# Reordered hand-over from the first FFN to the attention stage, across the Pool, Scalar, Vector and Tensor streams

A Trainium2 kernel in raw Bass, reviewed for correctness before it was run.

## The reference

~~~python
import numpy as np
import jax
import jax.numpy as jnp
def _softmax(x, axis=-1):
    return jax.nn.softmax(x, axis=axis)
def _gelu(x):
    return jax.nn.gelu(x, approximate=True)
def _silu(x):
    return jax.nn.silu(x)
def _sigmoid(x):
    return jax.nn.sigmoid(x)
def _layernorm(x, axis=-1, eps=1e-05):
    m = jnp.mean(x, axis=axis, keepdims=True)
    v = jnp.var(x, axis=axis, keepdims=True)
    return (x - m) / jnp.sqrt(v + eps)
def _scatter_add(tgt, idx, src, axis=0):
    return tgt.at[idx].add(src)
def _segment_sum(src, seg, n):
    return jax.ops.segment_sum(src, seg, n)
kernel_name = 'mk_macaron_d1_jaxref_r4_c71fda'
def setup_inputs(seed: int=0):
    np.random.seed(seed)
    _w = jnp.asarray
    def _L0_attn_setup():
        import jax, jax.numpy as jnp
        import numpy as np
        D_MODEL = 256
        key = jax.random.key(seed)
        kx, kq, kk, kv, ko = jax.random.split(key, 5)
        s = 1.0 / np.sqrt(D_MODEL)
        return {'x': jax.random.normal(kx, (4, 1024, D_MODEL), dtype=jnp.float32), 'W_q': jax.random.normal(kq, (D_MODEL, D_MODEL), dtype=jnp.float32) * s, 'W_k': jax.random.normal(kk, (D_MODEL, D_MODEL), dtype=jnp.float32) * s, 'W_v': jax.random.normal(kv, (D_MODEL, D_MODEL), dtype=jnp.float32) * s, 'W_o': jax.random.normal(ko, (D_MODEL, D_MODEL), dtype=jnp.float32) * s}
    _L0_attn_in = _L0_attn_setup()
    def _L0_ffn_setup():
        import jax, jax.numpy as jnp
        import numpy as np
        B, S, H, FF, E = (4, 1024, 256, 1024, 8)
        EPS = 1e-05
        key = jax.random.key(seed)
        ks = jax.random.split(key, 8)
        std = 0.02
        return {'x': jax.random.normal(ks[0], (B, S, H), jnp.float32), 'norm_weight': jnp.ones((H,), jnp.float32), 'router_w': jax.random.normal(ks[1], (E, H), jnp.float32) * std, 'router_b': jnp.zeros((E,), jnp.float32), 'fc1_w': jax.random.normal(ks[2], (E, FF, H), jnp.float32) * std, 'fc1_b': jnp.zeros((E, FF), jnp.float32), 'fc2_w': jax.random.normal(ks[3], (E, H, FF), jnp.float32) * std, 'fc2_b': jnp.zeros((E, H), jnp.float32)}
    _L0_ffn_in = _L0_ffn_setup()
    _d = {'L0_attn_x': _L0_attn_in['x'], 'L0_attn_W_q': _L0_attn_in['W_q'], 'L0_attn_W_k': _L0_attn_in['W_k'], 'L0_attn_W_v': _L0_attn_in['W_v'], 'L0_attn_W_o': _L0_attn_in['W_o'], 'L0_ffn_norm_weight': _L0_ffn_in['norm_weight'], 'L0_ffn_router_w': _L0_ffn_in['router_w'], 'L0_ffn_router_b': _L0_ffn_in['router_b'], 'L0_ffn_fc1_w': _L0_ffn_in['fc1_w'], 'L0_ffn_fc1_b': _L0_ffn_in['fc1_b'], 'L0_ffn_fc2_w': _L0_ffn_in['fc2_w'], 'L0_ffn_fc2_b': _L0_ffn_in['fc2_b']}
    _x0 = _d['L0_attn_x']
    _d['L0_attn_x'] = jax.random.normal(jax.random.fold_in(jax.random.key(seed), 1), (32, 512, 256), dtype=_x0.dtype)
    del _x0
    return _d
def reference(L0_attn_x, L0_attn_W_q, L0_attn_W_k, L0_attn_W_v, L0_attn_W_o, L0_ffn_norm_weight, L0_ffn_router_w, L0_ffn_router_b, L0_ffn_fc1_w, L0_ffn_fc1_b, L0_ffn_fc2_w, L0_ffn_fc2_b):
    def _L0_attn_ref(x, W_q, W_k, W_v, W_o):
        import jax, jax.numpy as jnp
        import numpy as np
        D_MODEL = 256
        B, T, D = x.shape
        q = jnp.einsum('btd,ed->bte', x, W_q)
        k = jnp.einsum('btd,ed->bte', x, W_k)
        v = jnp.einsum('btd,ed->bte', x, W_v)
        scale = 1.0 / jnp.sqrt(jnp.asarray(D, x.dtype))
        scores = jnp.einsum('bqd,bkd->bqk', q, k) * scale
        causal = jnp.tril(jnp.ones((T, T), dtype=bool))
        scores = jnp.where(causal, scores, -jnp.inf)
        att = jax.nn.softmax(scores, axis=-1)
        y = jnp.einsum('bqk,bkd->bqd', att, v)
        out = jnp.einsum('btd,ed->bte', y, W_o)
        return out
    def _L0_ffn_ref(x, norm_weight, router_w, router_b, fc1_w, fc1_b, fc2_w, fc2_b):
        import jax, jax.numpy as jnp
        import numpy as np
        B, S, H, FF, E = (4, 1024, 256, 1024, 8)
        EPS = 1e-05
        b, s, h = x.shape
        T = b * s
        e = router_w.shape[0]
        cap = T // e
        x_flat = x.reshape(T, h)
        xn = x_flat * jax.lax.rsqrt(jnp.mean(x_flat * x_flat, axis=-1, keepdims=True) + EPS) * norm_weight
        logits = xn @ router_w.T + router_b
        probs = jax.nn.softmax(logits, axis=-1)
        gates, idx = jax.lax.top_k(probs.T, cap)
        xe = xn[idx]
        hmid = jnp.einsum('ech,efh->ecf', xe, fc1_w) + fc1_b[:, None, :]
        hmid = jax.nn.gelu(hmid, approximate=False)
        ye = jnp.einsum('ecf,ehf->ech', hmid, fc2_w) + fc2_b[:, None, :]
        flat_idx = idx.reshape(-1)
        weighted = (ye * gates[..., None]).reshape(-1, h)
        out = jnp.zeros((T, h), x.dtype).at[flat_idx].add(weighted)
        gate_sums = jnp.zeros((T, 1), x.dtype).at[flat_idx].add(gates.reshape(-1, 1))
        out = out / jnp.maximum(gate_sums, 1e-09)
        return out.reshape(b, s, h)
    x = L0_attn_x
    x = x + 0.5 * _L0_ffn_ref(_layernorm(x, axis=-1), L0_ffn_norm_weight, L0_ffn_router_w, L0_ffn_router_b, L0_ffn_fc1_w, L0_ffn_fc1_b, L0_ffn_fc2_w, L0_ffn_fc2_b)
    x = x + _L0_attn_ref(_layernorm(x, axis=-1), L0_attn_W_q, L0_attn_W_k, L0_attn_W_v, L0_attn_W_o)
    x = x + 0.5 * _L0_ffn_ref(_layernorm(x, axis=-1), L0_ffn_norm_weight, L0_ffn_router_w, L0_ffn_router_b, L0_ffn_fc1_w, L0_ffn_fc1_b, L0_ffn_fc2_w, L0_ffn_fc2_b)
    return x
_drawn_inputs = setup_inputs
def setup_inputs(seed=0):
    import zlib
    import numpy as np
    out = dict(_drawn_inputs(seed))
    spreads = {'L0_ffn_norm_weight': (1.0, 0.2),
     'L0_ffn_router_b': (0.0, 0.525),
     'L0_ffn_fc1_b': (0.0, 0.276),
     'L0_ffn_fc2_b': (0.0, 0.1)}
    factors = {}
    for name, (base, spread) in spreads.items():
        noise = np.random.default_rng([zlib.crc32(name.encode()), seed]).standard_normal(out[name].shape)
        drawn = base * np.exp(spread * noise) if base else spread * noise
        out[name] = jnp.asarray(drawn.astype(out[name].dtype))
    for name, factor in factors.items():
        out[name] = (out[name] * factor).astype(out[name].dtype)
    return out
~~~

## The kernel before

This version passed the check below.

Parts that the change does not touch are left out, as marked.

~~~python
from contextlib import ExitStack
import concourse.bass as bass
from concourse import mybir
from concourse.alu_op_type import AluOpType as ALU
F32 = mybir.dt.float32
F16 = mybir.dt.float16
BF16 = mybir.dt.bfloat16
I32 = mybir.dt.int32
U32 = mybir.dt.uint32
U8 = mybir.dt.uint8
I16 = mybir.dt.int16
ACT = mybir.ActivationFunctionType
AX = mybir.AxisListType
class Steps:
    def __init__(self, engine, sem):
        self.engine, self.sem, self.n = engine, sem, 0
    def done(self, instruction):
        instruction.then_inc(self.sem, 1)
        self.n = self.n + 1
    def sync(self):
        self.engine.wait_ge(self.sem, self.n)
    def link(self, instruction):
# ... lines 23 to 27 left out
def macaron(nc, x, wq, wk, wv, wo, wo_t, norm_w, router_t, router_b, fc1_t, fc1_b, fc2_t, fc2_b, out):
    P = 128
    B, S, D = x.shape
    T = B * S
    NE, _, FF = fc1_t.shape
    CAP = T // NE
    NT = T // P
    KD = D // P
    KF = FF // P
    TG = S // P
    NG = T // S
    NC = CAP // S
    SLOTS = CAP // P
    FC1 = (2, 3, 7)
    EPS = 1e-5
    WS = 64.0
    HS = 16.0
    YS = WS * HS
    SCORE = 1.0 / (D ** 0.5 * WS)
    BITS = 30
    ROUNDS = ((BITS - 16) // 2, 4, 4)
    SEARCH = sum(ROUNDS)
    OPENS = (0, ROUNDS[0], ROUNDS[0] + ROUNDS[1])
    UNITS = [4.0 ** (n - 1 - i) for n in ROUNDS for i in range(n)]
    MARK = 1024.0
    KEYS = T * NE // P
    SHARE = KEYS * 9 // 16
    HF = 4
    PER = P // NE
    RING = 4
    WIDE = 8
    LEAD = 7
    assert KD == 2 and TG == 4 and NC == 4 and PER * NE == P and NT == P
    xf = x.rearrange("b s d -> (b s) d")
    outf = out.rearrange("b s d -> (b s) d")
    x1_d = nc.dram_tensor("x1_d", [T, D], F32).ap()
    z_d = nc.dram_tensor("z_d", [T, D], F32).ap()
    gate_d = nc.dram_tensor("gate_d", [NE * T, 1], F32).ap()
# ... lines 66 to 70 left out
    with ctx:
        def sb(name, shape, dt, stack=ctx):
            return stack.enter_context(nc.sbuf_tensor(name, shape, dt))
        def sem(name):
            return ctx.enter_context(nc.semaphore(name))
# ... lines 76 to 100 left out
        nw = sb("nw", [P, KD], F32)
        nws = sb("nws", [P, KD], F32)
        rb = sb("rb", [P, NE], F32)
        b1 = sb("b1", [P, NE, KF], F32)
        warm = sb("warm", [P, 1], F32)
        rw = sb("rw", [P, KD, NE], F32)
        rws = sb("rws", [P, KD, NE], F32)
# ... lines 108 to 208 left out
        ps = [ctx.enter_context(nc.psum_tensor(f"ps{i}", [P, 2, 512], F32)) for i in range(4)]
# ... lines 210 to 265 left out
        DEPTH = 6
        EARLY = 3
        FINAL = NC * NE
# ... lines 269 to 274 left out
        ENGINES = 5
# ... lines 276 to 279 left out
        def _(sp):
# ... lines 281 to 312 left out
            def ffn_loads(layer):
                N0, E0 = layer * NC * NE, layer * NE
                LAST = NC * NE
# ... lines 316 to 337 left out
                w2_in(E0 + 1)
                for m in range(1, LAST):
                    n, ahead = N0 + m, (N0 + m) // NC + 2
                    if 3 <= m + 1 < LAST:
                        columns(n + 1)
                    if ahead < E0 + NE:
# ... lines 344 to 368 left out
            ffn_loads(0)
            for g in range(EARLY):
                final_rows(sp, g)
                x_in(g)
                if g > 0:
                    turned_rows(g - 1)
            final_rows(sp, EARLY)
            x_in(EARLY)
            x_in(EARLY + 1)
            for c in range(EARLY, NG + DEPTH):
                att_turn(c)
            for u in range(2):
# ... lines 381 to 386 left out
        def _(pool):
# ... lines 388 to 452 left out
            def ffn_rows(layer, rows, acc):
                N0, E0 = layer * NC * NE, layer * NE
                LAST = NC * NE
                def gather(n):
                    E, c = divmod(n, NC)
                    pool.wait_ge(s_idx, n + 1)
                    wait(pool, s_xsl, TG * (n - 1))
                    pool.sem_inc(s_passed[0], 1)
                    for t in range(TG):
                        k = TG * c + t
                        landed = s_first[t] if n == N0 else s_xe[n % 2]
                        pool.indirect_dma_start(xe[:, n % 2, t, :], None, rows,
                                                bass.IndirectOffsetOnAxis(ap=tok[:, E % 3, k:k + 1].bitcast(U32), axis=0)).then_inc(landed, 16)
                def weights(n):
                    E, c = divmod(n, NC)
                    pool.wait_ge(s_idx, n + 1)
                    wait(pool, s_ys, TG * NC * (E - 2))
                    pool.sem_inc(s_passed[0], 1)
                    for t in range(TG):
                        k = TG * c + t
                        pool.indirect_dma_start(weight[:, E % 3, k:k + 1], None, gate_d,
                                                bass.IndirectOffsetOnAxis(ap=gate_at[:, E % 3, k:k + 1].bitcast(U32), axis=0)).then_inc(s_weight[c], 16)
                def scatter(n, t0=0, t1=TG):
                    E, c = divmod(n, NC)
                    for t in range(t0, t1):
                        k = TG * c + t
                        if t == 0 or n >= N0 + LAST - 2:
                            pool.wait_ge(s_ys, TG * (n + 1) if n < N0 + LAST - 2 else TG * n + t + 1)
                            pool.sem_inc(s_passed[0], 1)
                        pool.indirect_dma_start(acc, bass.IndirectOffsetOnAxis(ap=tok[:, E % 3, k:k + 1].bitcast(U32), axis=0),
                                                ys[:, n % 2, t, :], None, compute_op=ALU.add).then_inc(s_sc[n % 2], 16)
                gather(N0)
                gather(N0 + 1)
                gather(N0 + 2)
                gate_sums(layer)
                gather(N0 + 3)
                gates(layer)
                pool.wait_ge(s_gate_d, 16 * (layer + 1))
                weights(N0)
                weights(N0 + 1)
                pool.wait_ge(s_copy, 16)
                for m in range(2, LAST + 1):
                    if m + 2 < LAST:
                        gather(N0 + m + 2)
                    if m < LAST:
                        weights(N0 + m)
                    if layer == 0 and m >= LAST - 1:
                        scatter(m - 1, 0, 2)
                        row_low(m - (LAST - 1))
                        scatter(m - 1, 2, TG)
                        first_factors(m - (LAST - 1) + 1)
                    else:
                        for n in scattered(m):
                            scatter(N0 + n)
                    if layer == 0 and m == LAST - 2:
                        first_factors(0)
            def row_low(z):
                pool.wait_ge(s_zrh, z + 1)
                pool.tensor_tensor(zr[:, :, 1, :], zz[:, z % 2], zr[:, :, 0, :], ALU.subtract).then_inc(s_zrl, 1)
            def first_factors(c):
                pool.wait_ge(s_mv, c + (NG // 2 + 1))
                wait(pool, s_z, c + (NG - 1))
                wait(pool, s_lge, c + (NG - WIDE + 1))
                row_factors(c % 2, 1, c % WIDE, sigma[:, c % WIDE:c % WIDE + 1, :]).then_inc(s_scale, 1)
            ffn_rows(0, z_d, x1_d)
            def second_logits(n):
                pool.wait_ge(s_scale2, n + 1)
                rows = slice(n * TG, (n + 1) * TG)
                steps.link(pool.tensor_tensor(logits[:, rows, :], x2[:, n % 2, :, D:D + NE],
                                              zs[:, WIDE + n % 2, :].unsqueeze(2).broadcast_to([P, TG, NE]), ALU.mult))
                pool.tensor_tensor(logits[:, rows, :], logits[:, rows, :], rb[:, :].unsqueeze(1).broadcast_to([P, TG, NE]),
                                   ALU.add).then_inc(s_fin, 1)
            def att_turn(c):
                z, r = c - 1, c - 5
                if on(r):
                    pool.wait_ge(s_mv2, r + 1)
                    wait(pool, s_z2, r - 1)
                    wait(pool, s_fin, r - 1)
                    row_factors(2 + r % 2, 1, WIDE + r % 2).then_inc(s_scale2, 1)
                    second_logits(r)
                if on(z):
                    row_low(z)
                if on(c):
                    first_factors(c)
            for c in range(EARLY, NG + DEPTH):
                att_turn(c)
            stage_end(pool, 2)
            ffn_rows(1, z_d, outf)
            for u in range(2):
                pool.wait_ge(s_sc[u], 16 * TG * NC * NE)
            pool.sem_inc(s_phase, 1)
            pool.wait_ge(s_phase, ENGINES * 3)
        @block.scalar
        def _(act):
            steps = Steps(act, s_act)
            def copy(dst, src, **kw):
                return act.activation(dst, src, ACT.Copy, **kw)
            act.wait_ge(s_small, 16 * 4)
            steps.link(copy(nws[:, :], nw[:, :], scale=WS))
            for k in range(KD):
                steps.link(copy(rws[:, k, :], rw[:, k, :], scale=nws[:, k:k + 1]))
                steps.link(copy(rw_h[:, k, :], rws[:, k, :]))
            copy(nbias[:, 0:1], nws[:, 0:1]).then_inc(s_split, 1)
            def attention_weights():
                act.wait_ge(s_gm, 1)
# ... lines 558 to 587 left out
            def route(layer):
                act.wait_ge(s_route, 3 * layer + 1)
                act.activation(logits[:, :, :], logits[:, :, :], ACT.Exp).then_inc(s_exp, 1)
                act.wait_ge(s_top, layer + 1)
                octets = flat(ps[1][:, :, :]).bitcast(U8).rearrange("p (n four) -> p n four", four=4)
# ... lines 593 to 609 left out
            def rows(dst, src, at, zat, part):
                for t in part:
                    last = act.activation(dst[:, t, :], src[:, t, 0:D], ACT.Identity, bias=zb[:, at, t:t + 1], scale=zs[:, zat, t:t + 1])
                return last
            def z_rows(z, half):
                if half == 0:
                    act.wait_ge(s_scale, z + (NG // 2 + 1))
                    wait(act, s_zrl, z - 1)
                    rows(zz[:, z % 2], xa[:, z % WIDE], z % 2, z % WIDE, (0, 1))
                else:
                    rows(zz[:, z % 2], xa[:, z % WIDE], z % 2, z % WIDE, (2, 3)).then_inc(s_z, 1)
            def z_high(z):
                act.wait_ge(s_z, z + (NG + 1))
                wait(act, s_zc, 16 * TG * z)
                copy(zr[:, :, 0, :], zz[:, z % 2]).then_inc(s_zrh, 1)
            def ffn(layer):
                N0, E0 = layer * NC * NE, layer * NE
                LAST = NC * NE
# ... lines 628 to 645 left out
                def w1_hi(E, k):
                    if k == 0:
                        act.wait_ge(s_w1d, 16 * (E + 1))
                        wait(act, s_h, KF * NC * (E - 1))
                    copy(w1_h[:, E % 2, k, :], w1_st[:, k, :], scale=nws[:, k:k + 1]).then_inc(s_w1h, 1)
                def w2_hi(E, h):
                    if h == 0:
                        act.wait_ge(s_w2d, 16 * (E + 1))
                        wait(act, s_y, TG * NC * (E - 1))
                    part = slice(h * KF // 4, (h + 1) * KF // 4)
                    copy(w2_h[:, E % 2, part, :], w2_st[:, part, :], scale=WS).then_inc(s_w2h, 1)
                def y_out(n, t):
                    E, c = divmod(n, NC)
                    k = TG * c + t
                    if t == 0:
                        act.wait_ge(s_weight[c], 16 * TG * (E + 1))
                        wait(act, s_sc[n % 2], 16 * TG * (n // 2))
                    act.wait_ge(s_yb, TG * n + t + 1)
                    copy(ys[:, n % 2, t, :], yb[:, n % 2, t, :], scale=weight[:, E % 3, k:k + 1]).then_inc(s_ys, 1)
                act.activation(warm[:, :], nws[:, 0:1], ACT.Gelu)
                for k in range(KD):
                    w1_hi(E0, k)
                for h in range(4):
                    w2_hi(E0, h)
                rows_hi(N0)
                for m in range(LAST + 1):
                    n = N0 + m
                    ahead, c = n // NC + 1, n % NC
                    for t in range(TG):
                        if m < LAST:
                            gelu(n, 2 * t)
                            gelu(n, 2 * t + 1)
                        for done, block in scaled(m, t):
                            y_out(N0 + done, block)
                        if t == 0 and m + 1 < LAST:
                            rows_hi(n + 1)
                        if ahead < E0 + NE:
                            if c == 1 and t % 2 == 1:
                                w1_hi(ahead, t // 2)
                            if c == 2:
                                w2_hi(ahead, t)
                        if layer == 0 and m >= LAST - 1:
                            if t in (0, 1):
                                z_rows(m - (LAST - 1), t)
                            if t == 2:
                                z_high(m - (LAST - 1))
            route(0)
            ffn(0)
            def hi_half(ready, n, dst, done, k):
                act.wait_ge(ready, KD * n + (k + 1))
                copy(dst[:, k, :], bank(4 + k)).then_inc(done, 1)
            def v_hi(n, h):
                act.wait_ge(s_v, KD * n + (h + 1))
                copy(v_h[:, n % 2, 2 * h:2 * h + 2, 0:D], bank(4 + h).rearrange("p (t d) -> p t d", d=D)).then_inc(s_vh, 1)
            def v_router_hi(n):
                act.wait_ge(s_zrw, n + 1)
                wait(act, s_o, TG * (n - 1))
                products = bank(7)[:, 0:2 * TG * NE].rearrange("p (t two e) -> p t two e", two=2, e=NE)
                copy(v_h[:, n % 2, :, D:D + NE], products[:, :, 1, :]).then_inc(s_vrh, 1)
            def pth(a, q):
                act.wait_ge(s_ptp, TG * a + (q + 1))
                wait(act, s_o, TG * a + (q - 1))
                copy(pt_h[:, q % 2, 0:P * (q + 1)], bank(6 + q % 2)[:, 0:P * (q + 1)]).then_inc(s_pth, 1)
            def att_turn(c):
                z, f, a, r = c - 1, c - 3, c - 4, c - 5
                def exponent(q):
                    act.wait_ge(s_max, TG * a + (q + 1))
                    wait(act, s_ptp, TG * (a - 1) + (q + 1))
                    if q == 0:
                        wait(act, s_x2, TG * (a - 1))
                    act.activation(pr[:, q, 0:P * (q + 1)], bank(q)[:, 0:P * (q + 1)], ACT.Exp,
                                   bias=nbias[:, q:q + 1], scale=SCORE, accum_out=rsum[:, a % 2, q:q + 1]).then_inc(s_prob, 1)
                if on(a):
                    v_router_hi(a)
                    exponent(0)
                    exponent(1)
                    exponent(2)
                    pth(a, 0)
                    pth(a, 1)
                    exponent(3)
                if on(f):
                    hi_half(s_u, f, u_h, s_uh, 0)
                if c == EARLY:
                    hi_half(s_u, f, u_h, s_uh, 1)
                if on(z):
                    z_rows(z, 0)
                if on(f) and c > EARLY:
                    hi_half(s_u, f, u_h, s_uh, 1)
                if on(a):
                    pth(a, 2)
                    pth(a, 3)
                if on(z):
                    z_rows(z, 1)
                if on(f):
                    v_hi(f, 0)
                if on(z):
                    z_high(z)
                if on(r):
                    act.wait_ge(s_scale2, r + 1)
                    wait(act, s_zst[r % 2], 16 * (NG // 2) + 16 * (r // 2))
                    rows(z2[:, r % 2], x2[:, r % 2], 2 + r % 2, WIDE + r % 2, (0, 1))
                if on(f):
                    v_hi(f, 1)
                if on(r):
                    rows(z2[:, r % 2], x2[:, r % 2], 2 + r % 2, WIDE + r % 2, (2, 3)).then_inc(s_z2, 1)
            for c in range(EARLY, NG + DEPTH):
                att_turn(c)
            stage_end(act, 2)
            route(1)
            ffn(1)
            stage_end(act, 3)
        @block.vector
        def _(dve):
            steps = Steps(dve, s_dve)
            link = steps.link
            def bc_j(ap):
                return ap.unsqueeze(2).broadcast_to([P, NE, P])
            dve.wait_ge(s_const, 1)
            dve.wait_ge(s_split, 1)
            link(dve.tensor_scalar(apart[:, :], apart[:, :], NE - 1, None, ALU.bitwise_and))
            link(dve.tensor_scalar(same_one[:, :], apart[:, :], 0.0, None, ALU.is_equal))
            link(dve.tensor_scalar(same_two[:, :], same_one[:, :], 2.0, None, ALU.mult))
            link(dve.tensor_scalar(same_neg[:, :], same_one[:, :], -1.0, None, ALU.mult))
            for k in range(KD):
                link(dve.tensor_tensor(rw_l[:, k, :], rws[:, k, :], rw_h[:, k, :], ALU.subtract))
            def attention_weights():
                dve.wait_ge(s_gmh, 1)
                for n, (lo, hi) in enumerate(((g_l, g_h), (m_l, m_h))):
                    for k in range(KD):
                        last = dve.scalar_tensor_tensor(lo[:, k, :], bank(4 + n)[:, k * D:(k + 1) * D], WS, hi[:, k, :],
                                                        ALU.mult, ALU.subtract)
                last.then_inc(s_rrd, 1)
            def router_columns(step):
                dve.wait_ge(s_rr, step)
                if step == 1:
                    for k in range(KD):
                        last = dve.scalar_tensor_tensor(r16[:, k, 0, :], bank(4)[:, 0:NE], -1.0 / D, rws[:, k, :], ALU.mult, ALU.add)
                elif step == 2:
                    last = dve.tensor_copy(wo_r[:, :, :], bank(4)[:, NE:NE + KD * NE].rearrange("p (k e) -> p k e", k=KD))
                else:
                    link(dve.tensor_copy(r16[:, :, 1, :], bank(4)[:, 4 * NE:4 * NE + KD * NE].rearrange("p (k e) -> p k e", k=KD)))
                    link(dve.tensor_copy(r16_h[:, :, :, :], r16[:, :, :, :]))
                    last = dve.tensor_tensor(r16_l[:, :, :, :], r16[:, :, :, :], r16_h[:, :, :, :], ALU.subtract)
# ... lines 789 to 961 left out
            def count_slots(e, E, q):
# ... lines 963 to 978 left out
                dve.tensor_scalar(gate_at[:, E % 3, part], tok_f[:, part], first_row[:, e, :], None, ALU.add).then_inc(s_idx, 1)
            def first_stats(c):
                dve.wait_ge(s_in[c % WIDE], 16 * (NG // WIDE + c // WIDE + 1))
                wait(dve, s_scale, c + (NG // 2 - 1))
                stats(xa[:, c % WIDE], c % 2).then_inc(s_mv, 1)
            def ffn(layer):
                N0, E0 = layer * NC * NE, layer * NE
                LAST = NC * NE
# ... lines 987 to 994 left out
                def w1_lo(E, k):
                    dve.wait_ge(s_w1h, KD * E + k + 1)
                    dve.scalar_tensor_tensor(w1_l[:, E % 2, k, :], w1_st[:, k, :], nws[:, k:k + 1], w1_h[:, E % 2, k, :],
                                             ALU.mult, ALU.subtract).then_inc(s_w1, 1)
                def b2_rows(E):
                    dve.wait_ge(s_b2d, 16 * (E + 1))
                    dve.tensor_scalar(b2_now[:, E % 2], b2_st[:, :], YS, None, ALU.mult).then_inc(s_b2, 1)
                def y_bias(n, t):
                    dve.wait_ge(s_y, TG * n + t + 1)
                    wait(dve, s_ys, TG * (n - 2) + t + 1)
                    if n % NC == 0 and t == 0:
                        dve.wait_ge(s_b2, n // NC + 1)
                    dve.tensor_tensor(yb[:, n % 2, t, :], bank(4 + t % 2)[:, 0:D], b2_now[:, n // NC % 2], ALU.add).then_inc(s_yb, 1)
# ... lines 1008 to 1012 left out
                def first_turns(m, t):
# ... lines 1014 to 1024 left out
                    if (m, t) == (1, 3):
                        choice_8(layer)
                        gate_scale(layer)
                        tiles(1, E0 + 1)
                    if m >= 2 and t % 2 == 1:
                        count_slots(1, E0 + 1, 2 * (m - 2) + t // 2)
                first_choice(layer)
                tiles(0, E0, 0, 1)
                count_slots(0, E0, 0)
                w1_lo(E0, 0)
                tiles(0, E0, 1, NC)
                count_slots(0, E0, 1)
                rows_lo(N0, 0, 2)
                w1_lo(E0, 1)
                rows_lo(N0, 2, TG)
                b2_rows(E0)
                choice_1(layer)
                count_slots(0, E0, 2)
                choice_2(layer)
                for h in range(4):
                    w2_lo(E0, h)
                for m in range(LAST + 1):
                    n = N0 + m
                    ahead, c = n // NC + 1, n % NC
                    more = ahead < E0 + NE
                    if more and c == 0 and m > 0:
                        tiles(ahead - E0, ahead)
                    for t in range(TG):
                        if m < LAST:
                            hidden_lo(n, 2 * t)
                            hidden_lo(n, 2 * t + 1)
                        if m >= 1:
                            y_bias(n - 1, t)
                        if t == 0 and m + 1 < LAST:
                            rows_lo(n + 1)
                        if m < NC:
                            first_turns(m, t)
                        if more:
                            if m >= NC and c < 2 and t % 2 == 1:
                                count_slots(ahead - E0, ahead, 2 * c + t // 2)
                            if c == 2 and t < 2:
                                w1_lo(ahead, t)
                            if c == 2 and t == 3:
                                b2_rows(ahead)
                            if c == 3:
                                w2_lo(ahead, t)
                    if layer == 0 and LAST - 2 <= m < LAST:
                        first_stats(m - (LAST - 2))
            route(0)
            ffn(0)
            def lo_half(ready, n, dst, hi, done, k):
                dve.wait_ge(ready, KD * n + (k + 1))
                dve.tensor_tensor(dst[:, k, :], bank(4 + k), hi[:, k, :], ALU.subtract).then_inc(done, 1)
            def v_lo(n, h):
                dve.wait_ge(s_vh, KD * n + (h + 1))
                part = slice(2 * h, 2 * h + 2)
                dve.tensor_tensor(v_l[:, n % 2, part, 0:D], bank(4 + h).rearrange("p (t d) -> p t d", d=D), v_h[:, n % 2, part, 0:D],
                                  ALU.subtract).then_inc(s_vl, 1)
            def router_products(n):
                products = bank(7)[:, 0:2 * TG * NE].rearrange("p (t two e) -> p t two e", two=2, e=NE)
                dve.wait_ge(s_scale, n + (NG // 2 + 1))
                dve.wait_ge(s_vrh, n + 1)
                dve.scalar_tensor_tensor(xa[:, n % WIDE, :, D:D + NE], products[:, :, 0, :], 1.0 / WS,
                                         sigma[:, n % WIDE, :].unsqueeze(2).broadcast_to([P, TG, NE]), ALU.mult, ALU.mult)
                dve.tensor_tensor(v_l[:, n % 2, :, D:D + NE], products[:, :, 1, :], v_h[:, n % 2, :, D:D + NE], ALU.subtract).then_inc(s_lge, 1)
            def ptl(a, q):
                dve.wait_ge(s_pth, TG * a + (q + 1))
                dve.tensor_tensor(pt_l[:, q % 2, 0:P * (q + 1)], bank(6 + q % 2)[:, 0:P * (q + 1)],
                                  pt_h[:, q % 2, 0:P * (q + 1)], ALU.subtract).then_inc(s_ptl, 1)
            def residual(a, q, v, ring):
                if q == 0:
                    wait(dve, s_z2, a - 1)
                    wait(dve, s_x2st[v], 16 * (a // 2))
                    wait(dve, s_fin, a - 1)
                    dve.wait_ge(s_lge, NG + a + 1)
                    dve.wait_ge(s_prob, TG * (a + 1))
                    link(dve.tensor_scalar(rinv[:, :], rsum[:, v, :], WS, None, ALU.mult))
                    link(dve.reciprocal(rinv[:, :], rinv[:, :]))
                dve.wait_ge(s_o, TG * a + (q + 1))
                dve.scalar_tensor_tensor(x2[:, v, q, :], bank(q)[:, 0:D + NE], rinv[:, q:q + 1], xa[:, ring, q, :],
                                         ALU.mult, ALU.add).then_inc(s_x2, 1)
            def att_turn(c):
                f, a, r = c - 3, c - 4, c - 5
                v, ring = a % 2, a % WIDE
                def biases(q):
                    dve.wait_ge(s_s, TG * a + (q + 1))
                    if q == 0:
                        wait(dve, s_prob, TG * a)
                    link(dve.tensor_reduce(nmax[:, q:q + 1], bank(q)[:, 0:P * (q + 1)], AX.X, ALU.max, negate=True))
                    dve.tensor_scalar(nbias[:, q:q + 1], nmax[:, q:q + 1], SCORE, None, ALU.mult).then_inc(s_max, 1)
                if on(a):
                    biases(0)
                    biases(1)
                    router_products(a)
                    biases(2)
                    biases(3)
                    ptl(a, 0)
                    ptl(a, 1)
                if on(r):
                    dve.wait_ge(s_x2, TG * (r + 1))
                    wait(dve, s_scale2, r - 1)
                    stats(x2[:, r % 2], 2 + r % 2).then_inc(s_mv2, 1)
                if c == EARLY + 1:
                    first_stats(EARLY)
                if on(f):
                    lo_half(s_uh, f, u_l, u_h, s_ul, 0)
                    lo_half(s_uh, f, u_l, u_h, s_ul, 1)
                if c == EARLY:
                    first_stats(EARLY - 1)
                if on(a):
                    residual(a, 0, v, ring)
                    ptl(a, 2)
                    ptl(a, 3)
                    residual(a, 1, v, ring)
                if on(f):
                    v_lo(f, 0)
                if on(c) and c > EARLY:
                    first_stats(c)
                if on(a):
                    residual(a, 2, v, ring)
                if on(f):
                    v_lo(f, 1)
                if on(a):
                    residual(a, 3, v, ring)
            for c in range(EARLY, NG + DEPTH):
                att_turn(c)
            stage_end(dve, 2)
            route(1)
            ffn(1)
            stage_end(dve, 3)
        @block.tensor
        def _(pe):
            def split3(dst, lhs, rhs, first=True, last=True):
                (lh, ll), (rh, rl) = lhs, rhs
                pe.matmul(dst, lh, rh, start=first, stop=False)
                pe.matmul(dst, lh, rl, start=False, stop=False)
                return pe.matmul(dst, ll, rh, start=False, stop=last)
            pe.wait_ge(s_const, 1)
            def attention_weights():
                pe.wait_ge(s_wst, 16 * 5)
                for a, c, b in ((0, 1, 4), (2, 3, 5)):
                    for m in range(KD):
                        for k in range(KD):
                            last = pe.matmul(bank(b)[:, m * D:(m + 1) * D], wst[:, a, k, m * P:(m + 1) * P], wst[:, c, k, :],
                                             start=(k == 0), stop=(k == KD - 1))
                last.then_inc(s_gm, 1)
            def router_columns(step):
                pe.wait_ge(s_rrd, step)
                if step == 1:
                    for k in range(KD):
# ... lines 1175 to 1194 left out
            def logit_products(b, hi, lo):
                for t in range(TG):
                    for k in range(KD):
                        for n, (a, w) in enumerate(((hi, rw_h), (hi, rw_l), (lo, rw_h))):
                            last = pe.matmul(bank(b)[:, t * NE:(t + 1) * NE], a[:, k, t * P:(t + 1) * P], w[:, k, :],
                                             start=(k == 0 and n == 0), stop=(k == KD - 1 and n == 2))
                return last
            pe.wait_ge(s_split, 1)
# ... lines 1203 to 1252 left out
            def ffn(layer):
                N0, E0 = layer * NC * NE, layer * NE
                LAST = NC * NE
                def fc1(n, f):
                    E = n // NC
# ... lines 1258 to 1266 left out
                def fc2(n, t):
                    E = n // NC
# ... lines 1269 to 1286 left out
                for q in range(3):
                    pick(E0, q)
                for m in range(LAST + 1):
                    n = N0 + m
                    ahead, c = n // NC + 1, n % NC
                    for t in range(TG):
                        if m < LAST:
                            fc1(n, 2 * t)
                            fc1(n, 2 * t + 1)
                        if m >= 1:
                            fc2(n - 1, t)
                        if NC <= m and ahead < E0 + NE and c < 2 and t % 2 == 0:
                            pick(ahead, 2 * c + t // 2)
                        if (m, t) == (0, 3):
# ... lines 1301 to 1303 left out
                        if (m, t) == (1, 3):
                            other_places(layer)
                        if 2 <= m < NC and t % 2 == 0:
                            pick(E0 + 1, 2 * (m - 2) + t // 2)
            route(0)
# ... lines 1309 to 1326 left out
                last.then_inc(s_ptp, 1)
            def values(a, q):
                pe.wait_ge(s_ptl, TG * a + q + 1)
                if q == 0:
                    pe.wait_ge(s_vl, KD * (a + 1))
                    pe.wait_ge(s_lge, NG + a + 1)
                for k in range(q + 1):
                    cols = slice(k * P, (k + 1) * P)
                    last = split3(bank(q)[:, 0:D + NE], (pt_h[:, q % 2, cols], pt_l[:, q % 2, cols]), (v_h[:, a % 2, k, :], v_l[:, a % 2, k, :]),
                                  k == 0, k == q)
                last.then_inc(s_o, 1)
            def u_part(f, m):
                pe.wait_ge(s_zc, 16 * TG * (f + 1))
                wait(pe, s_vl, KD * (f - 1) + (m + 1))
                if f == 0:
                    pe.wait_ge(s_yb, TG * FINAL - 1 + m)
                for k in range(KD):
                    last = split3(ps[2][:, m, :], (g_h[:, k, m * P:(m + 1) * P], g_l[:, k, m * P:(m + 1) * P]),
                                  (zc[:, f % 3, 0, k, :], zc[:, f % 3, 1, k, :]), k == 0, k == KD - 1)
                last.then_inc(s_u, 1)
            def router_products(f):
                for t in range(TG):
                    for k in range(KD):
                        for n, (half, w) in enumerate(((0, r16_h), (0, r16_l), (1, r16_h))):
                            last = pe.matmul(bank(7)[:, 2 * t * NE:2 * (t + 1) * NE], zc[:, f % 3, half, k, t * P:(t + 1) * P],
                                             w[:, k].rearrange("p two e -> p (two e)"),
                                             start=(k == 0 and n == 0), stop=(k == KD - 1 and n == 2))
                last.then_inc(s_zrw, 1)
            def v_part(f, h):
                pe.wait_ge(s_ul, KD * f + (h + 1))
                for t in (2 * h, 2 * h + 1):
                    for k in range(KD):
                        cols = slice(t * P, (t + 1) * P)
                        last = split3(ps[2][:, h, (t % 2) * D:(t % 2 + 1) * D], (zc[:, f % 3, 0, k, cols], zc[:, f % 3, 1, k, cols]),
                                      (m_h[:, k, :], m_l[:, k, :]), k == 0, k == KD - 1)
                last.then_inc(s_v, 1)
            def att_turn(c):
                f, a = c - 3, c - 4
                if on(a):
                    for q in range(TG):
                        scores(a, a % 3, q)
                if on(a):
                    pt(a, 0)
                    pt(a, 1)
                if on(f):
                    u_part(f, 0)
                    u_part(f, 1)
                if on(a):
                    values(a, 0)
                    values(a, 1)
                    pt(a, 2)
                    pt(a, 3)
                if on(f):
                    v_part(f, 0)
                if on(a):
                    values(a, 2)
                if on(f):
                    v_part(f, 1)
                if on(a):
                    values(a, 3)
                if on(f):
                    wait(pe, s_ptl, TG * (a + 1))
                    router_products(f)
            for c in range(EARLY, NG + DEPTH):
                att_turn(c)
            stage_end(pe, 2)
            route(1)
            ffn(1)
            stage_end(pe, 3)
def kernel(L0_attn_x, L0_attn_W_q, L0_attn_W_k, L0_attn_W_v, L0_attn_W_o, L0_ffn_norm_weight, L0_ffn_router_w,
           L0_ffn_router_b, L0_ffn_fc1_w, L0_ffn_fc1_b, L0_ffn_fc2_w, L0_ffn_fc2_b):
    import numpy as np
    import concourse.bacc as bacc
    from concourse.bass_utils import run_bass_kernel_spmd
    def lay(a):
        return np.ascontiguousarray(a)
    experts, ff, _ = L0_ffn_fc1_w.shape
    arrays = {
        "x": lay(L0_attn_x),
        "wq": lay(L0_attn_W_q),
        "wk": lay(L0_attn_W_k),
        "wv": lay(L0_attn_W_v),
        "wo": lay(L0_attn_W_o),
        "wo_t": lay(np.asarray(L0_attn_W_o).T),
        "norm_w": lay(np.asarray(L0_ffn_norm_weight).reshape(-1, 128).T),
        "router_t": lay(np.asarray(L0_ffn_router_w).T),
# ... lines 1413 to 1419 left out
    args = {n: nc.dram_tensor(n, a.shape, mybir.dt.from_np(a.dtype), kind="ExternalInput").ap() for n, a in arrays.items()}
    out = nc.dram_tensor("out", arrays["x"].shape, F32, kind="ExternalOutput").ap()
# ... lines 1422 to 1425 left out
~~~

## The change

The change tightens the seam between the first expert FFN and the attention pipeline. Statistics and row factors for groups 0 to 2 are issued as soon as their rows are final, and the last scatters are interleaved around them. The Scalar engine loads the Exp table with a small warm-up activation once the last Gelu is done, and takes the first V halves before the next group's rows. The Tensor engine starts the second group's U product before the first probability transposes, so it does not idle while the first softmax runs.

~~~diff
--- before.py
+++ after.py
@@ -495,18 +495,23 @@
                     if m + 2 < LAST:
                         gather(N0 + m + 2)
                     if m < LAST:
                         weights(N0 + m)
-                    if layer == 0 and m >= LAST - 1:
+                    if layer == 0 and m == LAST - 2:
+                        first_factors(0)
+                    if layer == 0 and m == LAST - 1:
+                        scatter(m - 1, 0, TG - 1)
+                        row_low(0)
+                        scatter(m - 1, TG - 1, TG)
+                        first_factors(1)
+                    elif layer == 0 and m == LAST:
                         scatter(m - 1, 0, 2)
-                        row_low(m - (LAST - 1))
+                        row_low(1)
+                        first_factors(2)
                         scatter(m - 1, 2, TG)
-                        first_factors(m - (LAST - 1) + 1)
                     else:
                         for n in scattered(m):
                             scatter(N0 + n)
-                    if layer == 0 and m == LAST - 2:
-                        first_factors(0)
             def row_low(z):
                 pool.wait_ge(s_zrh, z + 1)
                 pool.tensor_tensor(zr[:, :, 1, :], zz[:, z % 2], zr[:, :, 0, :], ALU.subtract).then_inc(s_zrl, 1)
             def first_factors(c):
@@ -683,13 +688,19 @@
                             if c == 1 and t % 2 == 1:
                                 w1_hi(ahead, t // 2)
                             if c == 2:
                                 w2_hi(ahead, t)
-                        if layer == 0 and m >= LAST - 1:
+                        if layer == 0 and m == LAST - 1:
+                            if t in (1, 2):
+                                z_rows(0, t - 1)
+                            if t == 3:
+                                z_high(0)
+                                act.activation(warm[:, :], nws[:, 0:1], ACT.Exp)
+                        if layer == 0 and m == LAST:
                             if t in (0, 1):
-                                z_rows(m - (LAST - 1), t)
+                                z_rows(1, t)
                             if t == 2:
-                                z_high(m - (LAST - 1))
+                                z_high(1)
             route(0)
             ffn(0)
             def hi_half(ready, n, dst, done, k):
                 act.wait_ge(ready, KD * n + (k + 1))
@@ -726,8 +737,10 @@
                 if on(f):
                     hi_half(s_u, f, u_h, s_uh, 0)
                 if c == EARLY:
                     hi_half(s_u, f, u_h, s_uh, 1)
+                    v_hi(f, 0)
+                    v_hi(f, 1)
                 if on(z):
                     z_rows(z, 0)
                 if on(f) and c > EARLY:
                     hi_half(s_u, f, u_h, s_uh, 1)
@@ -735,17 +748,17 @@
                     pth(a, 2)
                     pth(a, 3)
                 if on(z):
                     z_rows(z, 1)
-                if on(f):
+                if on(f) and c > EARLY:
                     v_hi(f, 0)
                 if on(z):
                     z_high(z)
                 if on(r):
                     act.wait_ge(s_scale2, r + 1)
                     wait(act, s_zst[r % 2], 16 * (NG // 2) + 16 * (r // 2))
                     rows(z2[:, r % 2], x2[:, r % 2], 2 + r % 2, WIDE + r % 2, (0, 1))
-                if on(f):
+                if on(f) and c > EARLY:
                     v_hi(f, 1)
                 if on(r):
                     rows(z2[:, r % 2], x2[:, r % 2], 2 + r % 2, WIDE + r % 2, (2, 3)).then_inc(s_z2, 1)
             for c in range(EARLY, NG + DEPTH):
@@ -1067,8 +1080,10 @@
                             if c == 2 and t == 3:
                                 b2_rows(ahead)
                             if c == 3:
                                 w2_lo(ahead, t)
+                        if layer == 0 and (m, t) == (LAST, 2):
+                            first_stats(2)
                     if layer == 0 and LAST - 2 <= m < LAST:
                         first_stats(m - (LAST - 2))
             route(0)
             ffn(0)
@@ -1128,10 +1143,8 @@
                     first_stats(EARLY)
                 if on(f):
                     lo_half(s_uh, f, u_l, u_h, s_ul, 0)
                     lo_half(s_uh, f, u_l, u_h, s_ul, 1)
-                if c == EARLY:
-                    first_stats(EARLY - 1)
                 if on(a):
                     residual(a, 0, v, ring)
                     ptl(a, 2)
                     ptl(a, 3)
@@ -1364,12 +1377,15 @@
                 f, a = c - 3, c - 4
                 if on(a):
                     for q in range(TG):
                         scores(a, a % 3, q)
+                if c == EARLY + 1:
+                    u_part(f, 0)
+                    u_part(f, 1)
                 if on(a):
                     pt(a, 0)
                     pt(a, 1)
-                if on(f):
+                if on(f) and c != EARLY + 1:
                     u_part(f, 0)
                     u_part(f, 1)
                 if on(a):
                     values(a, 0)
~~~

## The check

The check is the build for the chip, then a run in the instruction-level simulator with its race detector on. The run must end, and the outputs must be finite and agree with the reference within bounds. The ways it can end:

A. it passes
B. a data race: two accesses to the same memory (SBUF, PSUM or DRAM) that nothing orders, a PSUM bank conflict among them
C. a semaphore race: a wait that different increments can meet, or an increment or clear that is not ordered with a wait and can change what the wait sees
D. deadlock or hang: instructions wait on each other for ever, whether the build finds the cycle, the simulator stops, or the run times out
E. NaN or inf turns up in an output or on the way
F. wrong values: finite, but they differ from the reference by more than the check allows
G. a read of memory that was never written or still holds another tile's data, or an access out of bounds
H. the build refuses the kernel: no space, an operand or instruction that the hardware rules do not allow, or a check of the builder such as low-precision accumulation
I. the chip stops the program with an error

## The review, before the run

Sizes: T=16384, NG=32, TG=4, NC=4, LAST=32, WIDE=8, EARLY=3. The definitions of `scattered`, `scaled`, `final_rows` and `stage_end` are not shown. The old last-two-chunk code (`scatter(m - 1, ...)`) implies a scatter lag of one chunk. If slots are in token order, rows of group g are final after chunk 28+g.

**Pool, m=30.** `first_factors(0)` now precedes the scatter of chunk 29.
- It needs `s_mv` ≥ 17 from `first_stats(0)`, at the end of Vector turn 30. That needs `x_in(0)`, hence scatter 28, which Pool issued at m=29.
- `weights(30)` still comes first, so `y_out(30, ·)` is not starved.
- There is no cycle, unless `scattered(30)` also holds chunk 28.

**Pool and Scalar, m=31.** `row_low(0)` sits after `scatter(30, 0..2)` and needs `z_high(0)` at Scalar (31,3).
- `z_high(0)` needs `z_rows(0, ·)` at t=1,2, which need `s_scale` ≥ 17 from m=30.
- Nothing there waits on `scatter(30, 3)`.
- `first_factors(1)` needs `first_stats(1)`, hence scatter 29, which is already issued.

**Pool and Vector, m=32.** `first_factors(2)` now precedes `scatter(31, 2..3)`.
- It needs `s_mv` ≥ 19. `first_stats(2)` runs at (32,2), after `y_bias(31,2)`.
- `x_in(2)` needs scatter 30 and sits behind `turned_rows(0)`, which needs `row_low(0)`. All of these are earlier.
- `y_bias(31,3)` is delayed but is needed only by `y_out(31,3)`, bank 5 and the last scatter. No cycle.

**Buffers.**
- `first_stats(2)` reuses statistics half 0 after `wait(dve, s_scale, 17)`, so `first_factors(0)` has read it.
- `first_factors(2)` overwrites `zb` half 0 after `s_z` ≥ 33, so `z_rows(0)` is done.
- `z_high(1)` waits `s_zc` ≥ 64 before overwriting `zr`.
- Each `first_stats` and `first_factors` index still runs exactly once, so the counts hold.

**Scalar, turn 3.** `v_hi(0,0)` and `v_hi(0,1)` follow both `hi_half` calls. PE needs only `s_ul` ≥ 1 and 2 from Vector's `lo_half`, which needs only `s_uh`. The guard `c > EARLY` on the old sites prevents a second copy.

**PE, turn 4.** `u_part(1, m)` waits `s_zc` ≥ 128 and `s_vl` ≥ m+1, so banks 4 and 5 have been read. It still follows all `scores(0, q)`, so single-buffered `u_h` and `u_l` are not overwritten early. The guard `c != EARLY + 1` avoids a duplicate.

**Exp warm-up.** `act.activation(warm[:, :], nws[:, 0:1], ACT.Exp)` comes after `gelu(31, 6)` and `gelu(31, 7)`. Later Scalar work in this FFN is Copy and Identity only. The writes to `warm` are on one engine, with semaphore round trips between them. The ordering is sound, but the value is not.
- The Trainium skill's "ScalarE: Activation LUTs" page gives ACTIVATE as func(scale·in + bias). With default scale and bias this is exp(nws).
- `copy(nws[:, :], nw[:, :], scale=WS)` makes `nws` equal to 64·norm_w.
- The drawn norm weight is exp(0.2·noise), not ones.
- fp32 exp overflows above 88.72, which means norm_w > 1.386, or noise > 1.63. That is about 5% of elements.
- Over the 128 partitions of column 0, six or seven are expected to give inf. The chance of none is near 0.1%.
- The older Gelu warm-up on the same operand is harmless, because gelu(64·w) is about 64·w.

Nothing shown reads `warm`, so `out` is untouched. If the simulator requires finite instruction results, the run stops here. If it looks only at values that are read, or only at outputs, the change passes. This line deserves the least trust.

**Numerics elsewhere.** No arithmetic changes and no new shapes or dtypes, so wrong values or a build refusal are unlikely.

Chances: A 37, B 4, C 2, D 6, E 47, F 2, G 1, H 1, I 0.

Forecast: E.

## The result

The version produced NaN or inf.

~~~text
NonfiniteError: dt.float32@nws_set:[[2, 128], [1, 1]]_acted has 5 nonfinite elements, 3.90625%
~~~

## The repair

A later version passed the same check. Against the failing version:

~~~diff
--- before.py
+++ after.py
@@ -688,19 +688,19 @@
                             if c == 1 and t % 2 == 1:
                                 w1_hi(ahead, t // 2)
                             if c == 2:
                                 w2_hi(ahead, t)
                         if layer == 0 and m == LAST - 1:
                             if t in (1, 2):
                                 z_rows(0, t - 1)
                             if t == 3:
                                 z_high(0)
-                                act.activation(warm[:, :], nws[:, 0:1], ACT.Exp)
+                                act.activation(warm[:, :], ones[:, 0:1], ACT.Exp)
                         if layer == 0 and m == LAST:
                             if t in (0, 1):
                                 z_rows(1, t)
                             if t == 2:
                                 z_high(1)
             route(0)
             ffn(0)
             def hi_half(ready, n, dst, done, k):
                 act.wait_ge(ready, KD * n + (k + 1))
~~~

## Why

The fault is one line that the change adds to the Scalar stream, at m = LAST - 1 = 31, t = 3 of the first FFN:

`act.activation(warm[:, :], nws[:, 0:1], ACT.Exp)`

Its purpose is to bring in the Exp table before the attention stage, so the result in `warm` is not needed by any line shown. The operand does matter, because Exp is applied to real data. The call gives no scale or bias, so with the defaults it computes exp(nws).

The operand is large. `copy(nws[:, :], nw[:, :], scale=WS)` with `WS = 64.0` makes `nws` equal to 64 times the norm weight. The later `setup_inputs` does not leave that weight at one: the entry `'L0_ffn_norm_weight': (1.0, 0.2)` draws it as exp(0.2·noise).

The largest fp32 number is about exp(88.72). The result therefore overflows where 64·w > 88.72, which is w > 1.386, or noise > ln(1.386)/0.2, about 1.63. A standard normal exceeds that about 5% of the time. Over 128 partitions this gives six or seven overflows on average, with only about one chance in a thousand of none.

The tool's message fits in each part.
- It names `nws` with the pattern `[[2, 128], [1, 1]]`. That is 128 partitions of a two-element row (`KD` = 2) with one element taken, which fits `nws[:, 0:1]`.
- The ending `_acted` fits a value that has passed through an activation function.
- Five nonfinite elements of 128 is 3.90625%, close to the expected number.

The version before already had `act.activation(warm[:, :], nws[:, 0:1], ACT.Gelu)` on the same operand, and it passed. Gelu of a positive number near 64 is about that number, so it stays finite. The operand was safe for Gelu and is not safe for Exp.

The repair changes only the operand, from `nws[:, 0:1]` to `ones[:, 0:1]`. The function is still Exp and the line stands in the same place, so it still asks for the Exp table. If `ones` holds 1.0, as its name says (its fill is among the lines left out), the result is about 2.72 in every partition. The overflow is thus removed at its source; no check is loosened. No line shown reads `warm`, so what was removed is a bad value in a scratch cell, and no line shown carries it to the output.

The rest of the change has nothing to do with the failure. The reordered scatters, `row_low` and `first_factors` on Pool stand unchanged in the repaired version, which passed. So do the moved `z_rows`, `z_high` and `v_hi`, the earlier `first_stats(2)` on Vector and the earlier `u_part` on the Tensor engine.

The evidence does not settle whether the elements were inf or NaN, since the message says only nonfinite; the arithmetic points to inf. It also does not show whether the failing version would have given a correct output with the check off (not run).

## On a chip

Probably only the checker objects: no line shown reads `warm`, so the overflowed values would reach no output, and nothing shown says that ScalarE stops on a nonfinite result. This rests on the code, with some lines left out, and no chip run is shown.

## The review in hindsight

The review found the fault and chose the right letter. The deciding step was to treat the warm-up as a real computation: "The ordering is sound, but the value is not." It then followed the operand back to `copy(nws[:, :], nw[:, :], scale=WS)` and to the drawn weights, and got a threshold of "norm_w > 1.386" and "six or seven are expected to give inf". The run showed five.

It also explained why the older Gelu line on the same operand did no harm, which separates the new line from the pattern it copies.

What held the chance of E to 47 was an open question about the checker: "If the simulator requires finite instruction results, the run stops here." No code shown could answer that, though ending E in The check already names NaN or inf "on the way" as well as in an output; the run settled it. The hand-over arguments rest partly on an unseen order of scatters, which the review states as an assumption. The repaired version passed with all of that reordering in place.

## What to carry to other kernels

When an activation is issued only to bring in a table, its result still has to be finite to pass a check like this one: this simulator run stopped at a nonfinite value that no line shown reads. Work out the range of the operand for the new function, with scale factors and the drawn spread of the inputs included. An operand that is safe for Gelu or Copy can overflow under Exp, so a warm-up copied with only the function changed needs a fresh look; for Exp, a small constant is a safer operand.
